# A change to a kernel

A Trainium2 kernel in Tile for eight cores. Each change is traced through the code before it is run; then its result is given, and at the end why.

## The reference

~~~python
import numpy as np
import jax
import jax.numpy as jnp
def _softmax(x, axis=-1):
    return jax.nn.softmax(x, axis=axis)
def _gelu(x):
    return jax.nn.gelu(x, approximate=True)
def _silu(x):
    return jax.nn.silu(x)
def _sigmoid(x):
    return jax.nn.sigmoid(x)
def _layernorm(x, axis=-1, eps=1e-05):
    m = jnp.mean(x, axis=axis, keepdims=True)
    v = jnp.var(x, axis=axis, keepdims=True)
    return (x - m) / jnp.sqrt(v + eps)
def _scatter_add(tgt, idx, src, axis=0):
    return tgt.at[idx].add(src)
def _segment_sum(src, seg, n):
    return jax.ops.segment_sum(src, seg, n)
kernel_name = 'mk_conv_seq_d1_conv_nchw512_r2_6f6ea7'
def setup_float32(seed: int=0):
    np.random.seed(seed)
    _w = jnp.asarray
    def _rec_inputs():
        import jax
        import jax.numpy as jnp
        _gk = jax.random.key(0)
        x = 7.22e-05 + 1 * jax.random.normal(jax.random.fold_in(_gk, 1), (4, 256, 32, 32), jnp.float32)
        return x
    x = _rec_inputs()
    def _L0_conv_setup():
        import jax, jax.numpy as jnp
        import numpy as np
        N_HEADS = 4
        N_GROUPS = 32
        EPS = 1e-05
        def _group_norm(x, w, b):
            bsz, c, h, wd = x.shape
            xg = x.reshape(bsz, N_GROUPS, c // N_GROUPS, h, wd)
            mean = xg.mean(axis=(2, 3, 4), keepdims=True)
            var = xg.var(axis=(2, 3, 4), keepdims=True)
            xg = (xg - mean) * jax.lax.rsqrt(var + EPS)
            x = xg.reshape(bsz, c, h, wd)
            return x * w[None, :, None, None] + b[None, :, None, None]
        def _conv1x1(x, w, b):
            return jnp.einsum('bchw,oc->bohw', x, w) + b[None, :, None, None]
        key = jax.random.key(0)
        ks = jax.random.split(key, 6)
        c = 256
        x = jax.random.normal(ks[0], (4, c, 32, 32), dtype=jnp.float32)
        s = 1.0 / np.sqrt(c)
        wq = jax.random.normal(ks[1], (c, c), dtype=jnp.float32) * s
        wk = jax.random.normal(ks[2], (c, c), dtype=jnp.float32) * s
        wv = jax.random.normal(ks[3], (c, c), dtype=jnp.float32) * s
        wp = jax.random.normal(ks[4], (c, c), dtype=jnp.float32) * s
        zeros = jnp.zeros((c,), dtype=jnp.float32)
        return {'x': x, 'gn_w': jnp.ones((c,), dtype=jnp.float32), 'gn_b': zeros, 'wq': wq, 'bq': zeros, 'wk': wk, 'bk': zeros, 'wv': wv, 'bv': zeros, 'wp': wp, 'bp': zeros}
    _L0_conv_all = _L0_conv_setup()
    _L0_conv_in = {k: v for k, v in _L0_conv_all.items() if k in ('gn_w', 'gn_b', 'wq', 'bq', 'wk', 'bk', 'wv', 'bv', 'wp', 'bp')}
    del _L0_conv_all
    return {'x': x, 'L0_conv_gn_w': _L0_conv_in['gn_w'], 'L0_conv_gn_b': _L0_conv_in['gn_b'], 'L0_conv_wq': _L0_conv_in['wq'], 'L0_conv_bq': _L0_conv_in['bq'], 'L0_conv_wk': _L0_conv_in['wk'], 'L0_conv_bk': _L0_conv_in['bk'], 'L0_conv_wv': _L0_conv_in['wv'], 'L0_conv_bv': _L0_conv_in['bv'], 'L0_conv_wp': _L0_conv_in['wp'], 'L0_conv_bp': _L0_conv_in['bp']}
def reference_float32(x, L0_conv_gn_w, L0_conv_gn_b, L0_conv_wq, L0_conv_bq, L0_conv_wk, L0_conv_bk, L0_conv_wv, L0_conv_bv, L0_conv_wp, L0_conv_bp):
    import jax
    import jax.numpy as jnp
    def _L0_conv_ref(x, gn_w, gn_b, wq, bq, wk, bk, wv, bv, wp, bp):
        import jax, jax.numpy as jnp
        import numpy as np
        N_HEADS = 4
        N_GROUPS = 32
        EPS = 1e-05
        def _group_norm(x, w, b):
            bsz, c, h, wd = x.shape
            xg = x.reshape(bsz, N_GROUPS, c // N_GROUPS, h, wd)
            mean = xg.mean(axis=(2, 3, 4), keepdims=True)
            var = xg.var(axis=(2, 3, 4), keepdims=True)
            xg = (xg - mean) * jax.lax.rsqrt(var + EPS)
            x = xg.reshape(bsz, c, h, wd)
            return x * w[None, :, None, None] + b[None, :, None, None]
        def _conv1x1(x, w, b):
            return jnp.einsum('bchw,oc->bohw', x, w) + b[None, :, None, None]
        bsz, c, h, wd = x.shape
        hd = c // N_HEADS
        hw = h * wd
        x_n = _group_norm(x, gn_w, gn_b)
        q = _conv1x1(x_n, wq, bq)
        k = _conv1x1(x_n, wk, bk)
        v = _conv1x1(x_n, wv, bv)
        def to_heads(t):
            return t.reshape(bsz, N_HEADS, hd, hw).transpose(0, 1, 3, 2)
        q, k, v = (to_heads(q), to_heads(k), to_heads(v))
        scale = hd ** (-0.5)
        attn = jnp.einsum('bhqd,bhkd->bhqk', q, k) * scale
        attn = jax.nn.softmax(attn, axis=-1)
        out = jnp.einsum('bhqk,bhkd->bhqd', attn, v)
        out = out.transpose(0, 1, 3, 2).reshape(bsz, c, h, wd)
        out = _conv1x1(out, wp, bp)
        return x + out
    def _gn(v, G=32, eps=1e-05):
        B_, C_, H_, W_ = v.shape
        g = v.reshape(B_, G, C_ // G, H_, W_)
        m = jnp.mean(g, axis=(2, 3, 4), keepdims=True)
        s = jnp.var(g, axis=(2, 3, 4), keepdims=True)
        return ((g - m) / jnp.sqrt(s + eps)).reshape(v.shape)
    def _ln_c(v, eps=1e-06):
        m = jnp.mean(v, axis=1, keepdims=True)
        s = jnp.var(v, axis=1, keepdims=True)
        return (v - m) / jnp.sqrt(s + eps)
    def _ln_t(v, eps=1e-05):
        m = jnp.mean(v, axis=-1, keepdims=True)
        s = jnp.var(v, axis=-1, keepdims=True)
        return (v - m) / jnp.sqrt(s + eps)
    def _to_tokens(v):
        B_, C_, H_, W_ = v.shape
        return v.reshape(B_, C_, H_ * W_).transpose(0, 2, 1)
    def _from_tokens(t, like):
        B_, C_, H_, W_ = like.shape
        return t.transpose(0, 2, 1).reshape(B_, C_, H_, W_)
    x = _L0_conv_ref(x, L0_conv_gn_w, L0_conv_gn_b, L0_conv_wq, L0_conv_bq, L0_conv_wk, L0_conv_bk, L0_conv_wv, L0_conv_bv, L0_conv_wp, L0_conv_bp)
    return x
_drawn_inputs = setup_float32
def setup_float32(seed=0):
    import zlib
    import numpy as np
    out = dict(_drawn_inputs(seed))
    spreads = {'L0_conv_gn_w': (1.0, 0.2),
     'L0_conv_gn_b': (0.0, 0.1),
     'L0_conv_bq': (0.0, 0.8),
     'L0_conv_bk': (0.0, 0.8),
     'L0_conv_bv': (0.0, 0.1),
     'L0_conv_bp': (0.0, 0.1)}
    factors = {}
    for name, (base, spread) in spreads.items():
        noise = np.random.default_rng([zlib.crc32(name.encode()), seed]).standard_normal(out[name].shape)
        drawn = base * np.exp(spread * noise) if base else spread * noise
        out[name] = jnp.asarray(drawn.astype(out[name].dtype))
    for name, factor in factors.items():
        out[name] = (out[name] * factor).astype(out[name].dtype)
    return out
def setup_inputs():
    return {k: jnp.asarray(v).astype(jnp.bfloat16) for k, v in setup_float32(0).items()}
def reference(**inputs):
    out = reference_float32(**{k: v.astype(jnp.float32) for k, v in inputs.items()})
    return jax.tree.map(lambda v: v.astype(jnp.bfloat16), out)
~~~

## The kernel

This version passes the check below.

~~~python
import math
import concourse.bass as bass
import concourse.bass_isa as bass_isa
import concourse.mybir as mybir
from concourse.libnrt import PhysicalAddress, get_dma_mask_from_physical, logical_to_physical_core_id
BF = mybir.dt.bfloat16
F32 = mybir.dt.float32
AF = mybir.ActivationFunctionType
ALU = mybir.AluOpType
ET = mybir.EngineType
C = 256
T = 1024
NB = 4
ORDER = [("p", 0), ("p", 1), ("o", 0), ("o", 1), ("p", 2), ("p", 3), ("o", 2), ("o", 3)]
TRADES = [(0, 2), (2, 3), (3, 4)]
EPS = 1e-5
LIMIT_BITS = 0x44000000
GUARD = (ET.PE, ET.DVE, ET.Pool)
def input_shard_spec():
    return {
        "x": (("core_a", "core_b"), None, None, None),
        "L0_conv_wq": ("hbm", None),
        "L0_conv_wk": ("hbm", None),
        "L0_conv_wv": ("hbm", None),
        "L0_conv_bq": ("hbm",),
        "L0_conv_bk": ("hbm",),
        "L0_conv_bv": ("hbm",),
    }
def kernel(tc, ins, outs):
    nc = tc.nc
    x = ins["x"][:, :, :, :].rearrange("b (ct p) h w -> (b ct) p (h w)", p=128)
    out_v = outs[0][:, :, :, :].rearrange("b (ct p) h w -> p (b ct) (h w)", p=128)
    from contextlib import ExitStack
    with ExitStack() as st:
        cp = st.enter_context(tc.tile_pool(name="cp", bufs=1))
        ep = st.enter_context(tc.tile_pool(name="ep", bufs=6))
        pp = st.enter_context(tc.tile_pool(name="pp", bufs=4))
        sp = st.enter_context(tc.tile_pool(name="spsum", bufs=3, space=bass.MemoryType.PSUM))
        mp = st.enter_context(tc.tile_pool(name="mpsum", bufs=2, space=bass.MemoryType.PSUM))
        pieces = [(0, 0, 2), (1, 0, 2), (2, 0, 1), (2, 1, 2), (3, 0, 1), (3, 1, 2)]
        recv = [cp.tile([128, 4, c1 - c0, 256], BF, name=f"recv{i}_{c0}") for i, c0, c1 in pieces]
        arecv = [cp.tile([128, hi - lo, 128], BF, name=f"arecv{lo}") for lo, hi in TRADES]
        cc = st.enter_context(
            tc.collective(replica_groups=[list(range(8))], shared_outs=[a[:] for a in arecv] + [r[:] for r in recv], sems=len(TRADES) + len(pieces))
        )
        st.enter_context(tc.manual_schedule(engines={ET.PE, ET.Activation, ET.DVE}))
        mine = nc.tensor.partition_id() % 2
        theirs = 1 - mine
        xt = cp.tile([128, 2, T], BF, name="xt")
        vrow = cp.tile([6, 128], BF, name="vrow")
        vrow2 = cp.tile([3, 128], BF, name="vrow2")
        wn = {n: cp.tile([128, C], BF, name=n + "_n") for n in ("wq", "wk", "wv")}
        wpn = cp.tile([128, 2, C], BF, name="wp_n")
        def ld_x(eng, ct, hh):
            eng.dma_start(out=xt[:, ct, hh * 512 : hh * 512 + 512], in_=x[ct][:, hh * 512 : hh * 512 + 512])
        def ld_w(eng, n):
            eng.dma_start(out=wn[n][:], in_=ins["L0_conv_" + n][:, :])
        def ld_v(eng, n, r, k):
            eng.dma_start(out=vrow[r : r + k, :], in_=ins["L0_conv_" + n][:].rearrange("(k p) -> k p", p=128))
        def ld_v2(eng, n, r, k):
            eng.dma_start(out=vrow2[r : r + k, :], in_=ins["L0_conv_" + n][:].rearrange("(k p) -> k p", p=128))
        nc.scalar.preload_act_table(AF.Abs_reciprocal_sqrt)
        ld_x(nc.sync, 0, 0)
        ld_x(nc.scalar, 0, 1)
        ld_x(nc.sync, 1, 0)
        ld_x(nc.scalar, 1, 1)
        ld_w(nc.sync, "wk")
        ld_w(nc.sync, "wq")
        ld_w(nc.sync, "wv")
        ld_v(nc.sync, "bq", 4, 1)
        ld_v(nc.sync, "bk", 5, 1)
        nc.sync.dma_start(out=wpn[:], in_=ins["L0_conv_wp"][:, :].rearrange("(ot p) c -> p ot c", p=128))
        warm = cp.tile([128, 512], BF, name="warm")
        ident = cp.tile([128, 128], BF, name="ident")
        nc.vector.memset(ident[:], 1.0)
        gmat = cp.tile([128, 128], F32, name="gmat")
        nc.vector.memset(gmat[:], 0.125)
        nc.vector.memset(warm[:], 0.0)
        epsc = cp.tile([128, 1], F32, name="epsc")
        nc.vector.memset(epsc[:], EPS)
        nc.gpsimd.affine_select(out=ident[:], in_=ident[:], compare_op=ALU.is_equal, fill=0.0, base=0, pattern=[[-1, 128]], channel_multiplier=1)
        g3 = gmat[:].rearrange("p (g e) -> p g e", e=8)
        nc.gpsimd.affine_select(out=g3, in_=g3, compare_op=ALU.is_ge, fill=0.0, base=0, pattern=[[-8, 16], [0, 8]], channel_multiplier=1)
        nc.gpsimd.affine_select(out=g3, in_=g3, compare_op=ALU.is_ge, fill=0.0, base=7, pattern=[[8, 16], [0, 8]], channel_multiplier=-1)
        ld_v(nc.gpsimd, "gn_w", 0, 2)
        ld_v(nc.gpsimd, "gn_b", 2, 2)
        ld_v2(nc.gpsimd, "bv", 0, 1)
        ld_v2(nc.gpsimd, "bp", 1, 2)
        v_sb = cp.tile([128, 8, 2, 65], BF, name="v_sb")
        nc.gpsimd.memset(v_sb[:, :, :, 64:65], 1.0)
        heads = cp.tile([128, 2], BF, name="heads")
        nc.gpsimd.memset(heads[:], 0.0)
        for j in range(2):
            nc.gpsimd.memset(heads[64 * j : 64 * j + 64, j : j + 1], 1.0)
        corr = cp.tile([128, 8, 128], F32, name="corr")
        nc.gpsimd.memset(corr[:], 0.0)
        root = cp.tile([128, 1], F32, name="root")
        nc.gpsimd.memset(root[:], math.exp(0.125))
        wps = mp.tile([128, 512], F32, name="m")
        def spin(n, cols, off=0):
            for _ in range(n):
                nc.tensor.matmul(wps[:, 0:cols], lhsT=warm[:, 0:128], rhs=warm[:, 0:cols], start=True, stop=True)
        for off in (mine, theirs):
            nc.tensor.matmul(wps[:, 0:128], lhsT=warm[:, 0:128], rhs=warm[:, bass.ds(off * 128, 128)], start=True, stop=True)
        spin(68, 38)
        st6 = cp.tile([128, 3, 6], F32, name="st6")
        mv = cp.tile([128, 2], F32, name="mv")
        s2 = cp.tile([128, 2], F32, name="s2")
        sm = cp.tile([128, 2, 2], F32, name="sm")
        junk = cp.tile([128, 2, 512], BF, name="junk")
        nc.vector.bn_stats(out=st6[:, 0, :], in_=xt[:, 0, 0:512])
        nc.vector.bn_aggr(out=mv[:], in_=st6[:, 0, :])
        nc.scalar.activation(junk[:, 0, :], xt[:, 0, 512:1024], AF.Copy, scale=1.0 / 1024, accum_out=s2[:, 0:1])
        nc.scalar.activation(junk[:, 1, :], xt[:, 0, 512:1024], AF.Square, scale=1024.0**-0.5, accum_out=s2[:, 1:2])
        nc.vector.bn_stats(out=st6[:, 1, :], in_=xt[:, 1, 0:512])
        nc.vector.bn_stats(out=st6[:, 2, :], in_=xt[:, 1, 512:1024])
        half = cp.tile([128, 2], F32, name="half")
        nc.scalar.activation(half[:, 0:1], mv[:, 0:1], AF.Square, scale=0.5**0.5)
        nc.scalar.activation(half[:, 1:2], mv[:, 1:2], AF.Identity, scale=0.5, bias=half[:, 0:1])
        nc.scalar.activation(sm[:, 0, 0:1], mv[:, 0:1], AF.Identity, scale=0.5, bias=s2[:, 0:1])
        nc.scalar.activation(sm[:, 0, 1:2], half[:, 1:2], AF.Identity, bias=s2[:, 1:2])
        nc.vector.bn_aggr(out=sm[:, 1, :], in_=st6[:, 1:3, :].rearrange("p a b -> p (a b)"))
        nc.vector.scalar_tensor_tensor(out=sm[:, 1, 1:2], in0=sm[:, 1, 0:1], scalar=sm[:, 1, 0:1], in1=sm[:, 1, 1:2], op0=ALU.mult, op1=ALU.add)
        gbank = mp.tile([128, 512], F32, name="m")
        gps = gbank[:, 0:4].rearrange("p (a b) -> p a b", a=2)
        wT = sp.tile([128, 2, 3, 128], BF, name="s")
        for w, n in enumerate(("wk", "wq", "wv")):
            for ct in range(2):
                nc.tensor.transpose(wT[:, ct, w, :], wn[n][:, ct * 128 : ct * 128 + 128], ident[:])
        nc.tensor.matmul(gbank[:, 0:4], lhsT=gmat[:], rhs=sm[:].rearrange("p a b -> p (a b)"), start=True, stop=True)
        vps = sp.tile([128, 6], BF, name="s")
        nc.tensor.transpose(vps[:], vrow[:], ident[0:6, 0:6])
        wr = cp.tile([128, 2, 3, 128], BF, name="wr")
        wt = cp.tile([128, 2, 3, 128], BF, name="wt")
        nvar = cp.tile([128, 2], F32, name="nvar")
        rstd = cp.tile([128, 2], F32, name="rstd")
        xn = [cp.tile([128, 2, 512], BF, name=f"xn{hh}") for hh in range(2)]
        vcol = cp.tile([128, 7], F32, name="vcol")
        nc.gpsimd.memset(vcol[:, 6:7], 0.0)
        vcol2 = cp.tile([128, 3], F32, name="vcol2")
        gbb = cp.tile([128, 2], BF, name="gbb")
        def centre(ct, hh):
            sl = slice(hh * 512, hh * 512 + 512)
            nc.vector.tensor_scalar(out=xn[hh][:, ct, :], in0=xt[:, ct, sl], scalar1=gps[:, ct, 0:1], scalar2=None, op0=ALU.subtract)
        for ct in range(2):
            nc.vector.tensor_scalar(out=nvar[:, ct : ct + 1], in0=gps[:, ct, 0:1], scalar1=gps[:, ct, 0:1], scalar2=gps[:, ct, 1:2], op0=ALU.mult, op1=ALU.subtract)
        nc.scalar.copy(wr[:], wT[:])
        nc.scalar.activation(rstd[:], nvar[:], AF.Abs_reciprocal_sqrt, scale=-1.0, bias=epsc[:])
        nc.scalar.copy(vcol[:, 0:6], vps[:])
        nc.scalar.copy(gbb[:], vps[:, 2:4])
        nc.scalar.preload_act_table(AF.Exp)
        centre(0, 0)
        centre(1, 0)
        def scale_w(eng, ct, lo, hi):
            eng.tensor_scalar(out=wt[:, ct, lo:hi, :], in0=wr[:, ct, lo:hi, :], scalar1=rstd[:, ct : ct + 1], scalar2=vcol[:, ct : ct + 1], op0=ALU.mult, op1=ALU.mult)
        scale_w(nc.vector, 0, 0, 2)
        scale_w(nc.vector, 1, 0, 2)
        spin(50, 52)
        bps = wps[:, 0:3]
        for k, w in enumerate((1, 0, 2)):
            for ct in range(2):
                nc.tensor.matmul(bps[:, k : k + 1], lhsT=wr[:, ct, w, :], rhs=gbb[:, ct : ct + 1], start=(k == 0 and ct == 0), stop=(k == 2 and ct == 1), skip_group_check=True)
        centre(0, 1)
        centre(1, 1)
        bias = cp.tile([128, 3], F32, name="bias")
        nc.vector.tensor_tensor(out=bias[:], in0=bps, in1=vcol[:, 4:7], op=ALU.add)
        for ct in range(2):
            scale_w(nc.gpsimd, ct, 2, 3)
        k_sb = cp.tile([128, T], BF, name="k_sb")
        q_sb = cp.tile([128, 8, 128], BF, name="q_sb")
        def mm_k(ps, hh):
            for ct in range(2):
                nc.tensor.matmul(ps, lhsT=wt[:, ct, 0, :], rhs=xn[hh][:, ct, :], start=(ct == 0), stop=(ct == 1))
        def mm_q(ps, hh, which):
            for ct in range(2):
                xv = xn[hh][:, ct, :].rearrange("p (i r) -> p i r", r=256)
                nc.tensor.matmul(ps, lhsT=wt[:, ct, 1, :], rhs=xv[:, :, bass.ds(which * 128, 128)], start=(ct == 0), stop=(ct == 1))
        def ev_q(ps, b0, n):
            nc.vector.tensor_scalar(out=q_sb[:, b0 : b0 + n, :], in0=ps, scalar1=bias[:, 0:1], scalar2=None, op0=ALU.add)
        def mm_v(ps, hh, ts=range(4)):
            for t in ts:
                for ct in range(2):
                    nc.tensor.matmul(ps[:, t, :], lhsT=xn[hh][:, ct, t * 128 : t * 128 + 128], rhs=wt[:, ct, 2, :], start=(ct == 0), stop=(ct == 1))
        def ev_v(ps, t0):
            nc.vector.tensor_copy(v_sb[:, t0 : t0 + 4, :, 0:64], ps[:].rearrange("p t (h d) -> p t h d", d=64))
        s_t = {}
        e_t = {}
        av_t = {}
        def mm_s(n):
            b, g = n // 2, n % 2
            kind, i = ORDER[b]
            qb = i + NB * (kind == "o")
            s = s_t[n] = sp.tile([128, 2, 4, 128], F32, name="s")
            for t4 in range(4):
                t = 4 * g + t4
                for j in range(2):
                    nc.tensor.matmul(s[:, j, t4, :], lhsT=k_sb[64 * j : 64 * j + 64, t * 128 : t * 128 + 128], rhs=q_sb[64 * j : 64 * j + 64, qb, :], start=True, stop=True)
        def do_exp(n):
            e = e_t[n] = ep.tile([128, 2, 4, 128], BF, name="e")
            if n == 15:
                for lo, hi in ((0, 3), (3, 4)):
                    nc.scalar.activation(e[:, :, lo:hi], s_t[n][:, :, lo:hi], AF.Exp, scale=0.125)
            else:
                nc.scalar.activation(e[:], s_t[n][:], AF.Exp, scale=0.125)
        bank = {}
        last = [None]
        def mm_av(n, k0=0, k1=4):
            b, g = n // 2, n % 2
            if b not in bank:
                bank[b] = mp.tile([128, 512], F32, name="m") if b < 7 else sp.tile([128, 512], F32, name="s")
            av = bank[b][:, 0:130].rearrange("p (j d) -> p j d", d=65)
            for t4 in range(k0, k1):
                for j in range(2):
                    last[0] = nc.tensor.matmul(
                        av[:, j, :],
                        lhsT=e_t[n][:, j, t4, :],
                        rhs=v_sb[:, 4 * g + t4, j, :],
                        start=(g == 0 and t4 == 0 and j == 0),
                        stop=(g == 1 and t4 == 3 and j == 1),
                        skip_group_check=True,
                    )
        a_t = {}
        atp = cp.tile([128, NB, 128], BF, name="atp")
        ato = cp.tile([128, NB, 128], BF, name="ato")
        def norm(b):
            av = bank[b][:, 0:130].rearrange("p (j d) -> p j d", d=65)
            r = pp.tile([128, 2], F32, name="r")
            nc.vector.reciprocal(r[:], av[:, :, 64])
            a_t[b] = pp.tile([128, 2, 64], BF, name="a")
            nc.vector.tensor_tensor(out=a_t[b][:], in0=av[:, :, 0:64], in1=r[:].unsqueeze(2).to_broadcast([128, 2, 64]), op=ALU.mult)
        def transp(b):
            tps = bank[b][:, 128:256]
            nc.tensor.matmul(tps, lhsT=a_t[b][:].rearrange("p h d -> p (h d)"), rhs=ident[:], start=True, stop=True)
            kind, i = ORDER[b]
            dst = atp if kind == "p" else ato
            if b < 1:
                nc.vector.tensor_scalar(out=dst[:, i, :], in0=tps, scalar1=bias[:, 2:3], scalar2=None, op0=ALU.add)
            else:
                nc.vector.scalar_tensor_tensor(out=dst[:, i, :], in0=tps, scalar=bias[:, 2:3], in1=corr[:, i + NB * (kind == "o"), :], op0=ALU.add, op1=ALU.add)
        wpt = cp.tile([128, 2, 2, 128], BF, name="wpt")
        def wp_turn(ps):
            for k, off in enumerate((mine, theirs)):
                for ot in range(2):
                    nc.tensor.transpose(ps[:, 2 * k + ot, :], wpn[:, ot, bass.ds(off * 128, 128)], ident[:])
            nc.vector.tensor_copy(wpt[:].rearrange("p a b c -> p (a b) c"), ps)
        def proj(i, b=None):
            if i < NB - 1:
                t = bank[b][:, 256:512] if b is not None else sp.tile([128, 512], F32, name="s")[:, 0:256]
                ops = [t[:, 0:128], t[:, 128:256]]
            else:
                ops = [mp.tile([128, 512], F32, name="m")[:, 0:128], sp.tile([128, 512], F32, name="s")[:, 0:128]]
            for k in range(i < NB - 2, 3):
                for ot in range(2):
                    if k == 0:
                        xv = xt[:, ot, i * 256 : i * 256 + 256]
                        lhsT, rhs = ident[:], xv[:, bass.ds(mine * 128, 128)]
                    elif k == 1:
                        lhsT, rhs = wpt[:, 1, ot, :], arecv[max(i - 1, 0)][:, i if i < 2 else 0, :]
                    else:
                        lhsT, rhs = wpt[:, 0, ot, :], ato[:, i, :]
                    first = b is None and (k == 0 if i == NB - 1 else k == int(i < NB - 2) and ot == 0)
                    nc.tensor.matmul(ops[ot], lhsT=lhsT, rhs=rhs, start=first, stop=(k == 2), skip_group_check=True)
            if i == NB - 2:
                for ot in range(2):
                    nc.scalar.activation(recv[2 + ot][:, 0, 0, 0:128], ops[ot], AF.Identity, bias=vcol2[:, 1 + ot : 2 + ot])
                return
            if i < NB - 2:
                return lambda: nc.vector.tensor_tensor(out=recv[i][:, 0, :, 0:128], in0=t.rearrange("p (o q) -> p o q", o=2), in1=xres[:, :, i, :], op=ALU.add)
            nc.scalar.activation(recv[4][:, 0, 0, 0:128], ops[0], AF.Identity, bias=vcol2[:, 1:2])
            nc.vector.tensor_scalar(out=recv[5][:, 0, 0, 0:128], in0=ops[1], scalar1=vcol2[:, 2:3], scalar2=None, op0=ALU.add)
        pb = sp.tile([128, 2, 512], F32, name="s")
        pc = sp.tile([128, 2, 512], F32, name="s")
        q01 = sp.tile([128, 2, 128], F32, name="s")
        def second_q(b):
            bank[b] = mp.tile([128, 512], F32, name="m")
            ps = bank[b][:, 256:512].rearrange("p (i q) -> p i q", i=2)
            mm_q(ps, 1, (theirs, mine)[b])
            ev_q(ps, 4 * b + 2, 2)
        mm_k(pb[:, 0, :], 0)
        nc.scalar.activation(k_sb[:, 0:512], pb[:, 0, :], AF.Identity, bias=bias[:, 1:2])
        mm_q(q01[:], 0, theirs)
        ev_q(q01[:], 0, 2)
        mm_k(pc[:, 0, :], 1)
        nc.scalar.activation(k_sb[:, 768:1024], pc[:, 0, 256:512], AF.Identity, bias=bias[:, 1:2])
        nc.vector.tensor_scalar(out=k_sb[:, 512:768], in0=pc[:, 0, 0:256], scalar1=bias[:, 1:2], scalar2=None, op0=ALU.add)
        nc.tensor.matmul(gbank[:, 8:11], lhsT=vrow2[:], rhs=ident[0:3, 0:3], start=True, stop=True)
        nc.vector.tensor_copy(vcol2[:], gbank[:, 8:11])
        own = mp.tile([128, 512], F32, name="m")
        own_q = own[:, 0:256].rearrange("p (i q) -> p i q", i=2)
        mm_q(own_q, 0, mine)
        ev_q(own_q, 4, 2)
        mm_s(0)
        do_exp(0)
        va = mp.tile([128, 4, 128], F32, name="m")
        mm_v(va, 0, (0, 1))
        mm_s(1)
        do_exp(1)
        wp_turn(own[:, 256:512].bitcast(BF).rearrange("p (a c) -> p a c", a=4))
        mm_v(va, 0, (2, 3))
        ev_v(va, 0)
        nc.gpsimd.tensor_tensor(out=bias[:, 2:3], in0=bias[:, 2:3], in1=vcol2[:, 0:1], op=ALU.add)
        mm_s(2)
        do_exp(2)
        vb = mp.tile([128, 4, 128], F32, name="m")
        mm_v(vb, 1)
        ev_v(vb, 4)
        sq = cp.tile([128, 2, T], BF, name="sq")
        flag = cp.tile([1, 1], F32, name="flag")
        bmax = cp.tile([128, 1], BF, name="bmax")
        def squares():
            nc.gpsimd.tensor_tensor(out=sq[:, 0], in0=k_sb[:], in1=k_sb[:], op=ALU.mult)
            q4 = q_sb[:].rearrange("p (a c i) b -> p c a (i b)", a=2, c=2)
            sq4 = sq[:, 1].rearrange("p (c a r) -> p c a r", c=2, a=2)
            nc.gpsimd.tensor_tensor(out=sq4[:, 0], in0=q4[:, 0], in1=q4[:, 0], op=ALU.mult)
            nc.vector.tensor_tensor(out=sq4[:, 1], in0=q4[:, 1], in1=q4[:, 1], op=ALU.mult)
        def longest(b):
            lps = bank[b][:, 480:512].rearrange("p (c j) -> p c j", j=2)
            for c in range(16):
                nc.tensor.matmul(lps[:, c, :], lhsT=sq[:, c // 8, (c % 8) * 128 : (c % 8) * 128 + 128], rhs=heads[:], start=True, stop=True, skip_group_check=True)
            nc.vector.tensor_reduce(out=bmax[:], in_=bank[b][:, 480:512], axis=mybir.AxisListType.X, op=ALU.max)
        def longest2(b):
            row = bank[b][0:1, 384:448].bitcast(BF)
            nc.tensor.transpose(row, bmax[:], ident[:])
            nc.vector.tensor_reduce(out=flag[:], in_=row, axis=mybir.AxisListType.X, op=ALU.max)
        s_x = cp.tile([128, 8, T], F32, name="s_x")
        e_x = cp.tile([128, 8, T], BF, name="e_x")
        red = cp.tile([128, T], F32, name="red")
        every = cp.tile([128, T], F32, name="every")
        def exact(done, live, pending, formed):
            ps = mp.tile([128, 512], F32, name="m")
            s_q, e_q = s_x[:].rearrange("p k q -> p q k"), e_x[:].rearrange("p k q -> p q k")
            for j in range(2):
                rows = slice(64 * j, 64 * j + 64)
                for t in range(8):
                    for hh in range(2):
                        nc.tensor.matmul(ps[:], lhsT=k_sb[rows, t * 128 : t * 128 + 128], rhs=q_sb[rows, 4 * hh : 4 * hh + 4, :].rearrange("p a b -> p (a b)"), start=True, stop=True)
                        nc.vector.tensor_copy(s_x[:, t, hh * 512 : hh * 512 + 512], ps[:])
                nc.vector.tensor_reduce(out=red[:], in_=s_q, axis=mybir.AxisListType.X, op=ALU.max)
                nc.gpsimd.partition_all_reduce(every[:], red[:], channels=128, reduce_op=bass_isa.ReduceOp.max)
                nc.vector.tensor_tensor(out=s_x[:], in0=s_x[:], in1=every[:].unsqueeze(1).to_broadcast([128, 8, T]), op=ALU.subtract)
                nc.gpsimd.tensor_tensor(out=e_x[:], in0=root[:].unsqueeze(2).to_broadcast([128, 8, T]), in1=s_x[:], op=ALU.pow)
                nc.vector.tensor_reduce(out=red[:], in_=e_q, axis=mybir.AxisListType.X, op=ALU.add)
                nc.gpsimd.partition_all_reduce(every[:], red[:], channels=128, reduce_op=bass_isa.ReduceOp.add)
                nc.vector.reciprocal(every[:], every[:])
                for hh in range(2):
                    for t in range(8):
                        nc.tensor.matmul(ps[rows, :], lhsT=v_sb[:, t, j, 0:64], rhs=e_x[:, t, hh * 512 : hh * 512 + 512], start=(t == 0), stop=(t == 7))
                    nc.vector.tensor_tensor(out=corr[rows, 4 * hh : 4 * hh + 4, :].rearrange("p a b -> p (a b)"), in0=ps[rows, :], in1=every[rows, hh * 512 : hh * 512 + 512], op=ALU.mult)
            for b in range(done):
                kind, i = ORDER[b]
                dst = atp if kind == "p" else ato
                nc.vector.tensor_scalar(out=dst[:, i, :], in0=corr[:, i + NB * (kind == "o"), :], scalar1=bias[:, 2:3], scalar2=None, op0=ALU.add)
            for n in live:
                nc.gpsimd.memset(e_t[n][:], 1.0)
            for n in pending:
                for j in range(2):
                    nc.tensor.matmul(s_t[n][:, j].rearrange("p a b -> p (a b)"), lhsT=warm[:, 0:128], rhs=warm[:], start=True, stop=True)
            for b in formed:
                nc.gpsimd.memset(a_t[b][:], 0.0)
            nc.gpsimd.memset(q_sb[:], 0.0)
            nc.gpsimd.memset(v_sb[:, :, :, 0:64], 0.0)
        mine_p = nc.gpsimd.partition_id() % 2
        xres = cp.tile([128, 2, 2, 128], F32, name="xres")
        def residuals():
            for ct in range(2):
                xv = xt[:, ct, 0:512].rearrange("p (i r) -> p i r", r=256)
                nc.gpsimd.tensor_scalar(out=xres[:, ct], in0=xv[:, :, bass.ds(mine_p * 128, 128)], scalar1=vcol2[:, 1 + ct : 2 + ct], scalar2=None, op0=ALU.add)
        def arms():
            for arm in tc.SwitchCoreId([ET.Pool, ET.SP], n=128):
                me, rank = int(arm) % 128, arm.logical % 8
                yield me, rank, [logical_to_physical_core_id(arm.logical - rank + r) for r in range(8)]
        def send(dst, src, sem, me, phys):
            a = PhysicalAddress.from_phys(phys)
            cc.remote_dma(dst, src, remote_sem=sem, pid=a.pnc, routing_id=a.rid, dma_engine_mask=get_dma_mask_from_physical(me, phys))
        def engines(src, dst):
            return bin(get_dma_mask_from_physical(src, dst)).count("1")
        def trade(k, me, rank, phys):
            lo, hi = TRADES[k]
            other = phys[rank ^ 1]
            send(arecv[k][:], atp[:, lo:hi, :], cc.sems[k], me, other)
            cc.wait_inc(cc.sems[k], engines(other, me), acquire=[arecv[k][:]])
        def gather(ks, me, rank, phys):
            for k in ks:
                i, c0, c1 = pieces[k]
                if rank:
                    for c in range(c1 - c0):
                        lo = 128 * (rank % 2)
                        send(recv[k][:, rank // 2, c, lo : lo + 128], recv[k][:, 0, c, 0:128], cc.sems[len(TRADES) + k], me, phys[0])
                else:
                    cc.wait_inc(cc.sems[len(TRADES) + k], (c1 - c0) * sum(engines(p, me) for p in phys[1:]), acquire=[recv[k][:]])
                    ov = out_v[:, :, i * 256 : i * 256 + 256].rearrange("p (b c) t -> p b c t", c=2)
                    nc.sync.dma_start(out=ov[:, :, c0:c1, :], in_=recv[k][:])
        mm_s(3)
        do_exp(3)
        second_q(0)
        mm_s(4)
        do_exp(4)
        mm_s(5)
        do_exp(5)
        second_q(1)
        squares()
        residuals()
        mm_av(0)
        mm_s(6)
        do_exp(6)
        mm_av(1)
        longest(0)
        mm_s(7)
        do_exp(7)
        longest2(0)
        norm(0)
        mm_av(2)
        with tc.issue_after(last[0].ins):
            tc.mark_branch_hint_location("guard", engines=[ET.PE])
        mm_av(3)
        norm(1)
        mm_s(8)
        transp(0)
        limit = nc.values_load(flag[:].bitcast(mybir.dt.int32), engines=GUARD)
        with tc.If(limit <= LIMIT_BITS, preferred_fallthrough_block=False, label="guard") as safe:
            pass
        with safe.Else():
            exact(1, (4, 5, 6, 7), (8,), (1,))
        transp(1)
        for arm in arms():
            trade(0, *arm)
        for n in (9, 10):
            mm_s(n)
            do_exp(n - 1)
        mm_av(4)
        mm_av(5)
        norm(2)
        mm_av(6)
        mm_av(7)
        norm(3)
        for n in (11, 12):
            mm_s(n)
            do_exp(n - 1)
        transp(2)
        transp(3)
        mm_s(13)
        do_exp(12)
        mm_av(8)
        mm_av(9)
        drain = proj(0, 4)
        norm(4)
        drain()
        mm_s(14)
        do_exp(13)
        mm_av(10)
        mm_av(11)
        drain = proj(1, 5)
        transp(4)
        norm(5)
        drain()
        for arm in arms():
            gather([0], *arm)
            trade(1, *arm)
            gather([1], *arm)
        mm_s(15)
        do_exp(14)
        mm_av(12)
        mm_av(13)
        norm(6)
        transp(5)
        for arm in arms():
            trade(2, *arm)
        do_exp(15)
        mm_av(14)
        transp(6)
        mm_av(15)
        norm(7)
        proj(2)
        transp(7)
        proj(3)
        for arm in arms():
            gather(range(2, len(pieces)), *arm)
~~~

## The check

Each version is built for the chip and then run in the instruction-level simulator with its race detector on. The run must end, and the outputs must be finite and agree with the reference within bounds. A version can fail by a data race, a semaphore race, a deadlock, NaN or inf, wrong values, a read of memory that it has not written, or a refusal by the build. The simulator fills memory that was never written with NaN and refuses most reads of bytes that still belong to an earlier tile. Tile gives a tile its slot at its first write; tiles of one tag take their slots in the order in which the code first writes them, while other ready work may be reordered; a deadlock over slots is found when the kernel is built. The race detector takes semaphore waits and drains, with what follows from them, as order. Queue order serves between TensorE's matmuls and transposes, except in the row-tile case below; on another engine it does not order a compute instruction's write after an earlier compute instruction's read, whatever the distance. It also counts as data races, when nothing orders them, two engines on one PSUM bank and 32-partition quadrant, reads included; two matmuls from different row tiles of one tiling mode into one bank and quadrant; and two Pool instructions in which different Q7 cores both read or both write the same 16 partitions, the cores being counted from each operand's start partition. A wait on an engine's compute instruction covers its earlier compute instructions. Most reads of SBUF or PSUM bytes last written under another tensor's name are refused, padding included.

## Change 1, to the kernel above

~~~diff
--- before.py
+++ after.py
@@ -33,7 +33,7 @@
     from contextlib import ExitStack
     with ExitStack() as st:
         cp = st.enter_context(tc.tile_pool(name="cp", bufs=1))
-        ep = st.enter_context(tc.tile_pool(name="ep", bufs=6))
+        ep = st.enter_context(tc.tile_pool(name="ep", bufs=8))
         pp = st.enter_context(tc.tile_pool(name="pp", bufs=4))
         sp = st.enter_context(tc.tile_pool(name="spsum", bufs=3, space=bass.MemoryType.PSUM))
         mp = st.enter_context(tc.tile_pool(name="mpsum", bufs=2, space=bass.MemoryType.PSUM))
@@ -234,7 +234,7 @@
             kind, i = ORDER[b]
             dst = atp if kind == "p" else ato
             if b < 1:
-                nc.vector.tensor_scalar(out=dst[:, i, :], in0=tps, scalar1=bias[:, 2:3], scalar2=None, op0=ALU.add)
+                return lambda: nc.vector.tensor_scalar(out=dst[:, i, :], in0=tps, scalar1=bias[:, 2:3], scalar2=None, op0=ALU.add)
             else:
                 nc.vector.scalar_tensor_tensor(out=dst[:, i, :], in0=tps, scalar=bias[:, 2:3], in1=corr[:, i + NB * (kind == "o"), :], op0=ALU.add, op1=ALU.add)
         wpt = cp.tile([128, 2, 2, 128], BF, name="wpt")
@@ -270,7 +270,8 @@
             nc.vector.tensor_scalar(out=recv[5][:, 0, 0, 0:128], in0=ops[1], scalar1=vcol2[:, 2:3], scalar2=None, op0=ALU.add)
         pb = sp.tile([128, 2, 512], F32, name="s")
         pc = sp.tile([128, 2, 512], F32, name="s")
-        q01 = sp.tile([128, 2, 128], F32, name="s")
+        pd = sp.tile([128, 2, 512], F32, name="s")
+        q01 = pd[:, 0, 0:256].rearrange("p (i q) -> p i q", i=2)
         def second_q(b):
             bank[b] = mp.tile([128, 512], F32, name="m")
             ps = bank[b][:, 256:512].rearrange("p (i q) -> p i q", i=2)
@@ -278,31 +279,34 @@
             ev_q(ps, 4 * b + 2, 2)
         mm_k(pb[:, 0, :], 0)
         nc.scalar.activation(k_sb[:, 0:512], pb[:, 0, :], AF.Identity, bias=bias[:, 1:2])
-        mm_q(q01[:], 0, theirs)
-        ev_q(q01[:], 0, 2)
-        mm_k(pc[:, 0, :], 1)
-        nc.scalar.activation(k_sb[:, 768:1024], pc[:, 0, 256:512], AF.Identity, bias=bias[:, 1:2])
+        mm_q(q01, 0, theirs)
+        ev_q(q01, 0, 2)
+        for ct in range(2):
+            for c in range(2):
+                nc.tensor.matmul(pc[:, c, 0:256], lhsT=wt[:, ct, 0, :], rhs=xn[1][:, ct, 256 * c : 256 * c + 256], start=(ct == 0), stop=(ct == 1))
+        nc.scalar.activation(k_sb[:, 768:1024], pc[:, 1, 0:256], AF.Identity, bias=bias[:, 1:2])
+        nc.tensor.matmul(gbank[:, 8:11], lhsT=vrow2[:], rhs=ident[0:3, 0:3], start=True, stop=True)
         nc.vector.tensor_scalar(out=k_sb[:, 512:768], in0=pc[:, 0, 0:256], scalar1=bias[:, 1:2], scalar2=None, op0=ALU.add)
-        nc.tensor.matmul(gbank[:, 8:11], lhsT=vrow2[:], rhs=ident[0:3, 0:3], start=True, stop=True)
         nc.vector.tensor_copy(vcol2[:], gbank[:, 8:11])
-        own = mp.tile([128, 512], F32, name="m")
-        own_q = own[:, 0:256].rearrange("p (i q) -> p i q", i=2)
-        mm_q(own_q, 0, mine)
-        ev_q(own_q, 4, 2)
+        own_q = mp.tile([128, 2, 128], F32, name="m")
+        mm_q(own_q[:], 0, mine)
+        ev_q(own_q[:], 4, 2)
         mm_s(0)
         do_exp(0)
-        va = mp.tile([128, 4, 128], F32, name="m")
-        mm_v(va, 0, (0, 1))
+        wp_turn(pd[:, 1, 0:256].bitcast(BF).rearrange("p (a c) -> p a c", a=4))
         mm_s(1)
         do_exp(1)
-        wp_turn(own[:, 256:512].bitcast(BF).rearrange("p (a c) -> p a c", a=4))
-        mm_v(va, 0, (2, 3))
+        va = mp.tile([128, 4, 128], F32, name="m")
+        mm_v(va, 0)
         ev_v(va, 0)
         nc.gpsimd.tensor_tensor(out=bias[:, 2:3], in0=bias[:, 2:3], in1=vcol2[:, 0:1], op=ALU.add)
         mm_s(2)
         do_exp(2)
         vb = mp.tile([128, 4, 128], F32, name="m")
-        mm_v(vb, 1)
+        mm_v(vb, 1, (0, 1))
+        mm_s(3)
+        do_exp(3)
+        mm_v(vb, 1, (2, 3))
         ev_v(vb, 4)
         sq = cp.tile([128, 2, T], BF, name="sq")
         flag = cp.tile([1, 1], F32, name="flag")
@@ -321,12 +325,12 @@
         def longest2(b):
             row = bank[b][0:1, 384:448].bitcast(BF)
             nc.tensor.transpose(row, bmax[:], ident[:])
-            nc.vector.tensor_reduce(out=flag[:], in_=row, axis=mybir.AxisListType.X, op=ALU.max)
+            return lambda: nc.vector.tensor_reduce(out=flag[:], in_=row, axis=mybir.AxisListType.X, op=ALU.max)
         s_x = cp.tile([128, 8, T], F32, name="s_x")
         e_x = cp.tile([128, 8, T], BF, name="e_x")
         red = cp.tile([128, T], F32, name="red")
         every = cp.tile([128, T], F32, name="every")
-        def exact(done, live, pending, formed):
+        def exact(done, live, formed):
             ps = mp.tile([128, 512], F32, name="m")
             s_q, e_q = s_x[:].rearrange("p k q -> p q k"), e_x[:].rearrange("p k q -> p q k")
             for j in range(2):
@@ -352,9 +356,6 @@
                 nc.vector.tensor_scalar(out=dst[:, i, :], in0=corr[:, i + NB * (kind == "o"), :], scalar1=bias[:, 2:3], scalar2=None, op0=ALU.add)
             for n in live:
                 nc.gpsimd.memset(e_t[n][:], 1.0)
-            for n in pending:
-                for j in range(2):
-                    nc.tensor.matmul(s_t[n][:, j].rearrange("p a b -> p (a b)"), lhsT=warm[:, 0:128], rhs=warm[:], start=True, stop=True)
             for b in formed:
                 nc.gpsimd.memset(a_t[b][:], 0.0)
             nc.gpsimd.memset(q_sb[:], 0.0)
@@ -390,8 +391,6 @@
                     cc.wait_inc(cc.sems[len(TRADES) + k], (c1 - c0) * sum(engines(p, me) for p in phys[1:]), acquire=[recv[k][:]])
                     ov = out_v[:, :, i * 256 : i * 256 + 256].rearrange("p (b c) t -> p b c t", c=2)
                     nc.sync.dma_start(out=ov[:, :, c0:c1, :], in_=recv[k][:])
-        mm_s(3)
-        do_exp(3)
         second_q(0)
         mm_s(4)
         do_exp(4)
@@ -401,32 +400,34 @@
         squares()
         residuals()
         mm_av(0)
+        mm_av(1)
+        norm(0)
         mm_s(6)
         do_exp(6)
-        mm_av(1)
-        longest(0)
+        mm_av(2)
+        longest(1)
         mm_s(7)
         do_exp(7)
-        longest2(0)
-        norm(0)
-        mm_av(2)
+        drains = longest2(0), transp(0)
+        for drain in drains:
+            drain()
+        mm_av(3)
         with tc.issue_after(last[0].ins):
             tc.mark_branch_hint_location("guard", engines=[ET.PE])
-        mm_av(3)
         norm(1)
-        mm_s(8)
-        transp(0)
+        for n in (8, 9):
+            mm_s(n)
+            do_exp(n)
         limit = nc.values_load(flag[:].bitcast(mybir.dt.int32), engines=GUARD)
         with tc.If(limit <= LIMIT_BITS, preferred_fallthrough_block=False, label="guard") as safe:
             pass
         with safe.Else():
-            exact(1, (4, 5, 6, 7), (8,), (1,))
+            exact(1, range(4, 10), (1,))
         transp(1)
         for arm in arms():
             trade(0, *arm)
-        for n in (9, 10):
-            mm_s(n)
-            do_exp(n - 1)
+        mm_s(10)
+        do_exp(10)
         mm_av(4)
         mm_av(5)
         norm(2)
@@ -435,18 +436,18 @@
         norm(3)
         for n in (11, 12):
             mm_s(n)
-            do_exp(n - 1)
+            do_exp(n)
         transp(2)
         transp(3)
         mm_s(13)
-        do_exp(12)
+        do_exp(13)
         mm_av(8)
         mm_av(9)
         drain = proj(0, 4)
         norm(4)
         drain()
         mm_s(14)
-        do_exp(13)
+        do_exp(14)
         mm_av(10)
         mm_av(11)
         drain = proj(1, 5)
@@ -458,14 +459,13 @@
             trade(1, *arm)
             gather([1], *arm)
         mm_s(15)
-        do_exp(14)
+        do_exp(15)
         mm_av(12)
         mm_av(13)
         norm(6)
         transp(5)
         for arm in arms():
             trade(2, *arm)
-        do_exp(15)
         mm_av(14)
         transp(6)
         mm_av(15)
~~~

### Trace

1. The diff, hunk by hunk.
 - `ep` goes from 6 to 8 buffers (SBUF).
 - `transp(b)` for b=0 returns its DVE drain as a lambda.
 - `pd` (two-bank "s" tile) replaces `q01`, which becomes a view of it.
 - The second K half goes to `pc[:, 0, 0:256]` and `pc[:, 1, 0:256]`. The `gbank[:, 8:11]` matmul moves up. `own_q` becomes its own "m" tile. `wp_turn` uses `pd[:, 1]`. `va` is one call and `vb` is split around `mm_s(3)`.
 - `longest2` returns its DVE reduce as a lambda. `exact` loses `pending`.
 - In the main sequence, `mm_av(0)`, `mm_av(1)`, `norm(0)` come first, then `longest(1)` after `mm_av(2)`, then `mm_av(3)` later. Each `do_exp(n)` follows its `mm_s(n)`.

2. SBUF space. An `e` tile is 2·4·128·2 = 2048 bytes per partition, so the growth is 4 KiB. The big items are `s_x` 32 KiB, `e_x` 16, `recv` 16, and `red` and `every` 4 each. With the rest the total is roughly 130 KiB against about 208. It fits.

3. Tag "s": three slots of two banks. The first-write order is wT, vps, pb, pd, pc, s0, s1, s2, s3.
 - `pd` needs wT, freed by `nc.scalar.copy(wr[:], wT[:])`; `pc` needs vps, freed by the `gbb` copy.
 - s0 takes pb after the ACT write of `k_sb[:, 0:512]`, and s1 takes pc after its two readers.
 - Does s2 wait on something later in PE order? `pd`'s last reader is the `tensor_copy` in `wp_turn`, written before `mm_s(1)`. So no cycle.
 - s3 needs s0, which `do_exp(0)` frees.

4. Tag "m": two slots. The order is wps, gbank, own_q, va, vb, bank0, bank1.
 - own_q needs wps, last read by the `bias` add. va needs gbank, last read by the `vcol2` copy, or own_q after `ev_q`.
 - vb needs own_q or gbank's slot, both free by then. bank0 needs va, freed by `ev_v(va, 0)`; bank1 needs vb, freed by `ev_v(vb, 4)`, which precedes `second_q(0)`.
 - In `exact`, `ps` needs bank0. Its last access is the `transp(0)` drain, run by `for drain in drains` before the guard. No deadlock.

5. The split K half. The loop interleaves c=0 and c=1 with `start=(ct == 0)`. Would the second start erase the first group's bits? `pc[:, 0, 0:256]` lies in the first 2 KiB bank and `pc[:, 1, 0:256]` in the second, so each start clears only its own bank. Columns: c=1 covers tokens 768:1024, which ACT writes to `k_sb[:, 768:1024]`; c=0 goes to 512:768. ACT and DVE now read different banks. Correct.

6. `pd` views. `q01` is 256 fp32 columns in bank 0 as [128, 2, 128]. `pd[:, 1, 0:256].bitcast(BF)` is 512 bf16 columns, four transposes of 128, unit step and even length. The copy to `wpt` reads only those columns, written under the name `pd`. Closed.

7. V tiles. In `mm_v` each t finishes both ct before the next t starts, so the starts inside one bank do no harm. Placing `mm_s(3)` between t=1 and t=2 of `vb` writes another tile's banks. `mm_s(3)` reads key tiles 4 to 7 and query block 1, all written by then.

8. Slots of `e`. By `do_exp(8)`, e0 has been read by `mm_av(0)`; `do_exp(9)` needs e1, read by `mm_av(1)`. `do_exp(10)` needs e2, read before the guard. Every s tile up to 9 has its exp before the guard, so dropping `pending` leaves no unread scores. `range(4, 10)` names existing `e_t` entries, and those are the ones read after the guard.

9. bank0. `mm_av(0)` and `mm_av(1)` complete the accumulation and `norm(0)` reads it. Then `longest2(0)` transposes into columns 384:448 and `transp(0)` writes 128:256 with start. Starts clear bits, not data, so both drains read intact values. Both PE writes come before both DVE reads, and Tile orders them by bank.

10. bank1. The PE, ACT and DVE streams are under `manual_schedule`, so the written order stands: `mm_av(2)`, `longest(1)`, `mm_s(7)`, `longest2(0)`, `transp(0)`, `mm_av(3)`.
 - For n=2, b=1 and g=0. `start=(g == 0 and t4 == 0 and j == 0)` fires once, and the other seven matmuls set or use the bits of `bank[1][:, 0:130]`. The sums after it cover key tiles 0 to 3.
 - `longest(1)` takes `lps = bank[1][:, 480:512]`, the same 2 KiB bank, and issues 16 matmuls with `start=True` across all 128 partitions. Are columns 0:130 safe, being disjoint? The Trainium skill's PSUM page says a `first_mm` matmul clears the bits of the whole bank in the quadrants it writes, whatever columns it names. All bits of columns 0:130 become clear.
 - For n=3, g=1, so no matmul starts. At t4=0 the j=0 write finds clear bits in columns 0:65 and overwrites; j=1 does the same in 65:130. t4=1, 2, 3 then accumulate. The partial sum of key tiles 0 to 3 is lost.
 - Does a refusal come first? Both loops carry `skip_group_check=True`, and that page says the chip raises no error.
 - The passing code had `longest(0)` after both `mm_av(0)` and `mm_av(1)`, so nothing was left to accumulate.

11. The size of the error. Column 64 of each head, the denominator, is also overwritten, so `norm(1)` divides consistently: no inf, but a softmax over keys 512:1024 only. `transp(1)` puts it in `atp[:, 1, :]`, which `trade(0)` sends to the other core of the pair; `proj(1, 5)` there uses it as `arecv[0][:, 1, :]`. On every core one query block is wrong in two of the four heads. Scores have a standard deviation above 1 and half the keys are gone, so the attention term shifts by about its own size, near 0.1 against outputs near 1. That is far above bf16 rounding.

12. Remaining places. `bmax` is reduced before `longest2(0)` transposes it. `flag` is written by the drain before `values_load`. `do_exp(15)` still precedes `mm_av(14)`, so bank7's "s" slot is available.

13. Ranking. Slots, space, races and reads of unwritten bytes all close. The one fault is step 10, certain on every schedule: the starts of `longest(1)` split the accumulation group of bank1, and half the keys drop out of one block. The values are finite and wrong. The only doubt is how wide the bounds are.

Verdict before the run: it gives wrong values (chance of passing: 5 in 100).

### Result

The version gave wrong values.

~~~text
AssertionError: relative error 2.592282e-02 > 2e-2
assert 0.025922817240169455 < 0.02
~~~

## Trying a fix

Step 10 found it. `longest(1)` starts in `bank[1]` between `mm_av(2)` and `mm_av(3)`, so block ("p", 1) loses key tiles 0 to 3. The message's 2.592282e-02 is the measured relative error and 2e-2 the bound: finite and only just over, fitting one damaged query block.

~~~diff
--- before.py
+++ after.py
@@ -406,5 +406,5 @@
         do_exp(6)
         mm_av(2)
-        longest(1)
+        longest(0)
         mm_s(7)
         do_exp(7)
~~~

By then `mm_av(0)` and `mm_av(1)` have closed the group in `bank[0]`, and its columns 480:512 are free since `second_q(0)` was drained. `mm_av(2)` and `mm_av(3)` then share `bank[1]` with no start between them. `longest(0)` must now wait for the reads of `norm(0)`, which need nothing later, so no cycle arises. No tile or slot is added. The remaining risk is a second fault hidden by the first, such as an unseen order over the slots; that weighs little. Chance of passing: 93 in 100.

The patched version passed the check.

The run confirms that the patched version keeps within the bounds in the simulator; it was not run on a chip. The patch cures the fault, since no start now falls inside the open group. It gives up only the separation of banks: the matmuls of `longest(0)` wait for the reads of `norm(0)`. Moving `longest(1)` behind `mm_av(3)` would also keep the group whole, but `longest2(0)`, which reads `bmax`, would have to move behind it, so `bmax` and `flag` would come later. No hunk was tested alone.

## Why change 1 failed

The deciding rule is on the Trainium skill's PSUM page: a starting matmul clears the written-bits of its whole bank in the quadrants it writes, and leaves the data. Before the change, `longest(0)` stood behind both `mm_av(0)` and `mm_av(1)`, so the group in its bank was already complete. A chip would be harmed too: that page reports the loss as measured, with no error raised.

The trace in hindsight. The forecast was right, and step 10 decided it. Step 11's size, "near 0.1 against outputs near 1", was an estimate rather than a derivation. The message gives only the relative error of the outputs, just above its limit, so step 13's doubt about the width of the bounds was well placed. The pass of the patched version shows, for the simulator, that nothing in it fails the check over the slot order of steps 3 and 4, the split K half of step 5, the `pd` views of step 6, the exp order of step 8 or the deferred drains of step 9. No second fault showed.

To carry over. When a change moves a starting matmul, points it at another PSUM bank, or moves the matmuls of an accumulation group around it, check that no accumulation group is half done in that bank and quadrant, even where the columns are disjoint.
